# A change to a kernel

A Trainium2 kernel in raw Bass. Each change is traced through the code before it is run; then its result is given, and at the end why.

## The inputs

From the reference program:

~~~python
kernel_name = 'mk_lm_tower_d1_tok_ids768_r4_c7bfab'
~~~

The reference program's inputs, by name, type and shape:

~~~text
x: int32 [32, 128]
mask_BS_i1_0: int32 [32, 128]
pos_BS: int32 [32, 128]
L0_tok_word_emb: float32 [30522, 192]
L0_tok_pos_emb: float32 [128, 192]
L0_tok_type_emb: float32 [2, 192]
L0_tok_gamma: float32 [192]
L0_tok_beta: float32 [192]
L0_attn_Wk: float32 [192, 192]
L0_attn_Wq: float32 [192, 192]
L0_attn_Wv: float32 [192, 192]
L0_ffn_router_w: float32 [8, 192]
L0_ffn_w1: float32 [8, 512, 192]
L0_ffn_w2: float32 [8, 192, 512]
~~~

## The kernel

This version passes the check below. Parts that the changes do not touch are left out, as marked.

~~~python
import concourse.bass as bass
from concourse import mybir
from contextlib import ExitStack
def tower_kernel(nc, ids, pt_rows, word_emb, pos_emb, type_emb, gamma, beta,
                 wq, wk, wv_t, router_t, w1_t, w2_t, out):
    fp32, fp16, bf16, i32, u32 = (mybir.dt.float32, mybir.dt.float16, mybir.dt.bfloat16,
                                  mybir.dt.int32, mybir.dt.uint32)
    ALU = mybir.AluOpType
    ACT = mybir.ActivationFunctionType
    AX = mybir.AxisListType.X
    P = 128
    D = word_emb.shape[1]
    D2 = D - P
    TILES = ids.shape[1]
    TOKENS = TILES * P
    E = router_t.shape[1]
    I = w1_t.shape[1] // E
    IC = I // P
    TOP = 2
    CH = 4
    CHUNKS = TILES // CH
    PAIRS = TILES // 2
# ... lines 23 to 30 left out
    LEAD = 2
    ctx = ExitStack()
    with ctx:
        def sb(name, shape, dt=fp32):
            return ctx.enter_context(nc.sbuf_tensor(name, shape, dt))
        def sem(name):
            return ctx.enter_context(nc.semaphore(name))
        sorted_rows = nc.dram_tensor("sorted_rows", (E * REGION + REST, ROW), fp16, kind="Internal").ap()
        y_rows = nc.dram_tensor("y_rows", (TOP * TOKENS + TRASH, D), fp32, kind="Internal").ap()
        stage = sb("stage", [P, E, 2, I])
        carved = [0]
        def carve(shape, dt=fp32):
            n = 1
            for x in shape:
                n *= x
            words = n if dt == fp32 else n // 2
            at, carved[0] = carved[0], carved[0] + words
            ap = stage[:].rearrange("p e a i -> p (e a i)")[:, at:at + words]
# ... lines 49 to 53 left out
        before = sb("before", [P, P], bf16)
        ones_b = sb("ones_b", [P, P], bf16)
        mean_w = sb("mean_w", [P, P])
        ones_f = sb("ones_f", [P, P])
        part = sb("part", [P, 2])
        part_i = sb("part_i", [P, 2], i32)
# ... lines 60 to 64 left out
        ids_sb = sb("ids_sb", [P, TILES], i32)
# ... lines 66 to 69 left out
        pt_ids = [sb(f"pt_ids{n}", [P, 2, CH * P], i32) for n in range(2)]
# ... lines 71 to 107 left out
        rt_f = sb("rt_f", [P, 2, E])
        rt = sb("rt", [P, 4, E], fp16)
# ... lines 110 to 122 left out
        slot = [sb(f"slot{n}", [P, TOP, CH], i32) for n in range(2)]
        w1 = sb("w1", [P, E, 4, I], fp16)
        w2 = sb("w2", [P, E, IC, 2, D], fp16)
        sq = sb("sq", [P, 3, 16])
        sqs = sb("sqs", [P, 7])
        scale_i = sb("scale_i", [P, 4, 2], i32)
        scale = sb("scale", [P, 8])
        cnt = sb("cnt", [P, E])
        cnt_i = sb("cnt_i", [P, E], i32)
# ... lines 132 to 135 left out
        row_f = sb("row_f", [P, SLOTS])
        e_i = sb("e_i", [P, SLOTS], i32)
        row_i = sb("row_i", [P, SLOTS], i32)
        base_i = sb("base_i", [P, E], i32)
        xin = [carve((ROW,), fp16) for n in range(4)]
        xT = [carve((3, P), fp16) for n in range(2)]
        hs = [carve((I,)) for n in range(2)]
        hT = [carve((2, IC, P), fp16) for n in range(2)]
        y_lo = [carve((D,)) for n in range(2)]
        y_sb = [carve((D,)) for n in range(4)]
        y_to = [sb(f"y_to{n}", [P, 1], i32) for n in range(4)]
        imp = sb("imp", [P, E])
# ... lines 148 to 153 left out
        pads = word_f[:, 0:n_pads].rearrange("p (n r) -> p n r", n=PADS)
        passed = word_f[:, n_pads:n_pads + SLOTS * E].rearrange("p (t e) -> p t e", e=E)
        BACK = 2
# ... lines 157 to 173 stand in the diff
        s_ac2 = sem("scalar_step")
        s_alone = sem("waits_alone")
        s_tab = sem("tables_ready")
        s_wqk, s_wqk_sb = sem("wqk_done"), sem("wqk_ready")
        s_oh, s_emb, s_embadd = sem("onehot_ready"), sem("emb_done"), sem("emb_added")
        s_wv, s_hv, s_coef = sem("word_variances_ready"), sem("h_variances_ready"), sem("coefs_ready")
        s_wg, s_hg, s_bg = sem("word_guesses_ready"), sem("h_guesses_ready"), sem("batch_guesses_ready")
        s_rowvar, s_bv = sem("rowvar_ready"), sem("batch_var_done")
        s_r2v, s_r2 = sem("second_variances_ready"), sem("second_guesses_ready")
        s_r2c, s_x2 = sem("second_coefs_ready"), sem("x2_ready")
        s_eps = sem("eps_ready")
        s_xn, s_xt, s_xtsb = sem("xn_ready"), sem("xnT_done"), sem("xnT_ready")
        s_g, s_gsb, s_v, s_vsb = sem("g_done"), sem("g_ready"), sem("v_done"), sem("v_ready")
        s_s, s_max, s_p = sem("scores_done"), sem("max_ready"), sem("p_ready")
        s_pt_, s_ptsb, s_o, s_res = sem("pT_done"), sem("pT_ready"), sem("o_done"), sem("residual_added")
        s_rows, s_x2t, s_x2tsb, s_lg = sem("rows_ready"), sem("x2T_done"), sem("x2T_ready"), sem("logits_done")
        s_lgx, s_ex, s_mk, s_rk = sem("logits_shifted"), sem("exp_ready"), sem("marks_ready"), sem("ranks_done")
        s_slot = sem("slots_ready")
        s_scat = [sem(f"scattered{n}") for n in range(4)]
        s_sq, s_sqs, s_scale = sem("squares_ready"), sem("squares_summed"), sem("scale_ready")
        s_whi, s_wlo = sem("w_high_ready"), sem("w_low_ready")
        s_base, s_plan, s_pads, s_pad = sem("bases_ready"), sem("plan_ready"), sem("padding_ready"), sem("padding_written")
        s_xin = [sem(f"x_in{n}") for n in range(4)]
        s_xft, s_xftsb, s_h1, s_hs = sem("xT_done"), sem("xT_ready"), sem("h_done"), sem("silu_ready")
        s_ht, s_hi, s_lo = sem("hT_done"), sem("hT_high_ready"), sem("hT_low_ready")
        s_y, s_ylo, s_ysb, s_to = sem("y_done"), sem("y_low_ready"), sem("y_ready"), sem("y_place_ready")
        s_ysc = [sem(f"y_scattered{n}") for n in range(4)]
        s_imp, s_wgt = sem("importance_done"), sem("weights_ready")
        s_back = [sem(f"y_back{n}") for n in range(backs)]
        s_fin = sem("result_ready")
        s_out = [sem(f"result_out{n}") for n in range(4)]
        class Steps:
            def __init__(self, eng, s):
                self.eng, self.s, self.n = eng, s, 0
            def did(self, ins):
                self.n += 1
                ins.then_inc(self.s, 1)
                return self.n
            def wait(self, link=None):
                self.eng.wait_ge(self.s, self.n if link is None else link)
        def alone(eng):
            eng.sem_inc(s_alone, 1)
        def need(eng, s, n):
            if n > 0:
                eng.wait_ge(s, n)
        def mm(out_, lhsT, rhs, start, stop):
            return nc.tensor.matmul(out_, lhsT, rhs, start=start, stop=stop)
# ... lines 221 to 230 left out
        def _(sp):
            sp.dma_start(ids_sb[:], ids).then_inc(s_ids, 16)
            sp.dma_start(tab[:, 0, :], pos_emb).then_inc(s_small, 16)
            sp.wait_ge(s_const, 1)
            for n in range(3):
                sp.dma_start(tab[32 * n:32 * n + 2, 1, :], type_emb).then_inc(s_small, 16)
            def chunk_ids(k):
                need(sp, s_oh, k - 1)
                sp.dma_start(pt_ids[k % 2][:], pt_rows[:, k, :, :].partition_broadcast(P)).then_inc(s_pt[k % 2], 16)
            chunk_ids(0)
            chunk_ids(1)
            sp.dma_start(gb[:, 0, :], gamma.partition_broadcast(P)).then_inc(s_gb, 16)
            sp.dma_start(gb[:, 1, :], beta.partition_broadcast(P)).then_inc(s_gb, 16)
            for dst, src in ((wq_sb, wq), (wk_sb, wk), (wv_sb, wv_t)):
                sp.dma_start(dst[:, 0, :], src[0:P, :]).then_inc(s_attw, 16)
                sp.dma_start(dst[0:D2, 1, :], src[P:D, :]).then_inc(s_attw, 16)
            sp.dma_start(rt_f[:, 0, :], router_t[0:P, :]).then_inc(s_rin, 16)
# ... lines 248 to 256 stand in the diff
            sp.dma_start(stage[:].rearrange("p e a i -> p (e a i)")[:, 0:E * IC * D], w2_t).then_inc(s_w2in, 16)
            sp.wait_ge(s_pads, 1)
            for e in range(E):
                sp.dma_start(sorted_rows[E * REGION + e * P:E * REGION + (e + 1) * P, :], pads[:, E + e, :].bitcast(fp16))\
                  .then_inc(s_pad, 16)
            sp.wait_ge(s_base, 1)
            for e in range(E):
                at = nc.sync.value_load(base_i[0:1, e:e + 1], min_val=0, max_val=E * REGION)
                sp.dma_start(sorted_rows[bass.ds(at, P), :], pads[:, e, :].bitcast(fp16)).then_inc(s_pad, 16)
            sp.wait_ge(s_pad, 2 * E * 16)
            sp.wait_ge(s_plan, 1)
            for n in range(4):
                sp.wait_ge(s_scat[n], 16 * TOP * CH * (CHUNKS // 4))
            with sp.Fori(0, SLOTS // 4) as i:
                for q in range(4):
                    at = nc.sync.value_load(row_i[0:1, bass.ds(i * 4 + q, 1)], min_val=0,
                                            max_val=E * REGION + REST - P)
                    sp.wait_ge(s_xft, i * 4 + (q + 1))
                    sp.wait_ge(s_to, i * 4 + (q + 1))
                    sp.dma_start(xin[q][:], sorted_rows[bass.ds(at, P), :]).then_inc(s_xin[q], 16)
            for q in range(4):
                sp.wait_ge(s_ysc[q], 16 * SLOTS // 4)
            y_v = y_rows[0:TOP * TOKENS, :].rearrange("(b p k) d -> p b (k d)", p=P, k=TOP)
            for g in range(TILES // BACK):
                need(sp, s_fin, g - backs + 1)
                sp.dma_start(back[g % backs].rearrange("p b k d -> p b (k d)"), y_v[:, BACK * g:BACK * (g + 1), :])\
                  .then_inc(s_back[g % backs], 16)
            for g in range(4):
                sp.wait_ge(s_out[g], 16 * TILES // BACK // 4)
        @block.gpsimd
        def _(pool):
# ... lines 288 to 297 left out
            links.did(gp.memset(ones_f[:], 1.0))
# ... lines 299 to 309 left out
            for dst, pat, mult in ((iota_e[:], [[1, E]], 0), (token2[:], [[2 * P, TILES]], 2),
                                   (base[:], [[REGION, E]], 0), (tile_no[:], [[1, SLOTS]], 0)):
                links.did(gp.iota(dst, pat, base=0, channel_multiplier=mult,
                                  allow_small_or_imprecise_dtypes=True))
            links.wait()
# ... lines 315 to 332 stand in the diff
                    links.did(gp.iota(pads[:, :, D + 1], [[TOP * P, PADS]], base=TOP * TOKENS, channel_multiplier=TOP,
                                      allow_small_or_imprecise_dtypes=True))
                    links.wait()
                    gp.nop().then_inc(s_pads, 1)
# ... lines 337 to 341 left out
            with pool.Fori(0, SLOTS // 4) as i:
                for q in range(4):
                    pool.wait_ge(s_ysb, i * 4 + (q + 1 + LEAD))
# ... lines 345 to 348 left out
        def _(pe):
# ... lines 350 to 352 left out
            def multiply_wq_wk():
                pe.wait_ge(s_attw, 6 * 16)
                for m, (lo, n) in enumerate(((0, P), (P, D2))):
                    mm(g[0:n, m * D:(m + 1) * D], wq_sb[:, 0, lo:lo + n], wk_sb[:, 0, :], True, False)
                    last = mm(g[0:n, m * D:(m + 1) * D], wq_sb[0:D2, 1, lo:lo + n], wk_sb[0:D2, 1, :], False, True)
                last.then_inc(s_wqk, 1)
            def embed(k, q):
                if q == 0:
                    pe.wait_ge(s_oh, k + 1)
                need(pe, s_embadd, 2 * k + q)
                for u in range(2):
                    dst = emb[:, u * D:(u + 1) * D]
                    t = slice((2 * q + u) * P, (2 * q + u + 1) * P)
                    for n in range(3):
                        mm(dst, onehot[:, 0, t], tab_p[n][:, 0, :], n == 0, False)
                    last = mm(dst, onehot[:, 1, t], type_p[:], False, True)
                last.then_inc(s_emb, 1)
            def batch_mean(k):
                pe.wait_ge(s_rowvar, k + 1)
                need(pe, s_lgx, k - 5 + 1)
                mm(small[:, AT_BATCH:AT_BATCH + CH], mean_w[:], rowvar[:], True, True).then_inc(s_bv, 1)
# ... lines 374 to 412 left out
            def attend(j):
                par = j % 2
                need(pe, s_res, j)
                if j == 0:
                    pe.wait_ge(s_sqs, 2)
                    mm(o[:, 2 * D:2 * D + 1], ones_f[:], sqs[:, 1:2], True, True)
                pe.wait_ge(s_ptsb, j + 1)
                pe.wait_ge(s_vsb, j + 1)
                for u in range(2):
                    last = mm(o[:, u * D:(u + 1) * D], prT[par][:, u, :], v_sb[par][:, u, :], True, True)
                last.then_inc(s_o, 1)
            x2t = x2t_b[:].bitcast(fp16)
            def transpose_rows(r, q):
                pe.wait_ge(s_rows, r + 1)
                need(pe, s_x2tsb, 2 * r + q)
# ... lines 428 to 433 left out
            def logits(r):
                need(pe, s_slot, r)
                need(pe, s_bg, min(r + 5, CHUNKS))
                for t in range(CH):
                    pe.wait_ge(s_x2tsb, 2 * r + t // 2 + 1)
                    for k, (a, b) in enumerate(((0, 0), (1, 0), (0, 1), (2, 2), (2, 3))):
                        last = mm(small[:, t * E:(t + 1) * E], x2T[:, t, a, :], rt[:, b, :], k == 0, k == 4)
                last.then_inc(s_lg, 1)
            def ranks(r):
                pe.wait_ge(s_mk, r + 1)
                need(pe, s_bg, min(r + 6, CHUNKS))
                at = AT_RANKS
                mm(small[:, at:at + (CH + 1) * E], before[:], marks[:].rearrange("p t e -> p (t e)"), True, False)
                for t in range(CH):
# ... lines 448 to 459 stand in the diff
                    mm(o[:, 2 * D:2 * D + 1], ones_f[:], sqs[:, 2:3], True, True).then_inc(s_sq, 1)
                if pair(j):
                    scores(j)
# ... lines 463 to 468 stand in the diff
                        project(j + 1)
                    if chunk(c - 2):
                        transpose_rows(c - 2, 0)
                    if pair(j):
                        transpose_p(j)
                    if chunk(c - 2):
                        transpose_rows(c - 2, 1)
                    if pair(j + 2):
                        transpose_xn(j + 2)
# ... lines 478 to 489 stand in the diff
                        transpose_p(j)
                    if pair(j + 2):
                        transpose_xn(j + 2)
            pe.wait_ge(s_slot, CHUNKS)
            mm(bank[7][:, 0:TILES * E], ones_f[:], probs[:].rearrange("p t e -> p (t e)"), True, True)\
# ... lines 495 to 497 left out
            for x in (s_xft,):
                pe.sem_inc(x, 4)
            for x in (s_h1, s_ht, s_y):
                pe.sem_inc(x, LEAD)
# ... lines 502 to 507 left out
            def experts(t, q, r):
                fixed = isinstance(t, int)
                if not fixed or 2 <= t <= SLOTS + 1:
                    par = (q - 2) % 2
                    pe.wait_ge(s_hs, t - 2 + 1 + LEAD)
                    pe.wait_ge(s_lo, t - 2 + LEAD - 1)
                    for c in range(IC):
# ... lines 515 to 517 left out
                if fixed and t == 0:
                    loaded[0] = (None,) * 4 + tuple(load_experts(0, 4))
                if fixed and t == SLOTS:
                    loaded[0] = tuple(load_experts(SLOTS - 4, 4)) + (None,) * 4
                if not fixed and q == 0:
                    loaded[0] = tuple(load_experts(r - 4, 8))
                if not fixed or 1 <= t <= SLOTS:
                    e = loaded[0][4 + q - 1]
                    pe.wait_ge(s_xftsb, t + LEAD)
                    pe.wait_ge(s_hs, t - 1 + LEAD - 1)
# ... lines 528 to 531 left out
                if not fixed or t < SLOTS:
                    pe.wait_ge(s_xin[q], r * 4 + 16)
                    pe.wait_ge(s_xftsb, t + LEAD)
# ... lines 535 to 537 left out
                if not fixed or 3 <= t:
                    e = loaded[0][4 + q - 3]
                    par = (q - 3) % 2
                    if fixed and t == 3:
                        pe.wait_ge(s_wlo, 3)
                    pe.wait_ge(s_lo, t - 3 + 1 + LEAD)
                    pe.wait_ge(s_ysb, t - 5 + 1 + LEAD)
# ... lines 545 to 550 left out
            pe.wait_ge(s_wlo, 2)
# ... lines 552 to 554 left out
        def _(dve):
# ... lines 556 to 577 left out
            did(ve.tensor_copy(part[:], part_i[:])); wait()
            ve.nop().then_inc(s_tab, 1)
            dve.wait_ge(s_gb, 32)
            u0, sh = scale_i, 23
            sc = scale[:].bitcast(i32)
            def exponent(dst, src, mul, add):
                did(ve.tensor_scalar(dst, src, mul, add, ALU.mult, ALU.add)); wait()
                did(ve.tensor_scalar(dst, dst, sh, None, ALU.arith_shift_left)); wait()
            def exponent_of(n):
                u = u0[:, n, 0:1]
                did(ve.tensor_copy(sqs[:, 3 + n:4 + n], bank[4][:, 2 * D:2 * D + 1])); wait()
                did(ve.tensor_scalar(u, sqs[:, 3 + n:4 + n].bitcast(i32), 24, None, ALU.logical_shift_right)); wait()
                return u
            def low(dst, src, hi, by):
                return ve.scalar_tensor_tensor(out=dst, in0=src, scalar=by, in1=hi, op0=ALU.mult, op1=ALU.subtract)
            def sum_squares(n, squares, cols):
                dve.wait_ge(s_ac, squares)
                ve.reduce_sum(sqs[:, n:n + 1], sq[:, n, 0:cols], axis=AX).then_inc(s_sqs, 1)
            def w1_scales():
                u = exponent_of(1)
                exponent(sc[:, 0:1], u, -1.0, 202.0)
                exponent(sc[:, 1:2], u, 1.0, 52.0)
                exponent(sc[:, 4:5], u, -1.0, 198.0)
                exponent(sc[:, 5:6], u, 1.0, 56.0)
                ve.nop().then_inc(s_scale, 1)
            def w2_scales():
                u = exponent_of(2)
                exponent(sc[:, 2:3], u, -1.0, 202.0)
                exponent(sc[:, 3:4], u, 1.0, 52.0)
                did(ve.tensor_tensor(scale[:, 6:7], scale[:, 3:4], scale[:, 5:6], ALU.mult)); wait()
                ve.nop().then_inc(s_scale, 1)
            def keep_wqk():
                dve.wait_ge(s_wqk, 1)
                did(ve.tensor_copy(wqk[:, 0, :], bank[1][:, 0:D]))
                did(ve.tensor_copy(wqk[0:D2, 1, :], bank[1][0:D2, D:2 * D])); wait()
                ve.nop().then_inc(s_wqk_sb, 1)
            w2_s = stage[:].rearrange("p e a i -> p (e a i)")[:, 0:E * IC * D].rearrange("p (e c d) -> p e c d", e=E, c=IC)
            def weights(j, part):
                if j == 0 and part == 0:
                    sum_squares(1, 17, 16)
                if W1_HIGH < j <= W1_HIGH + 8 and part % 2 == 0:
                    if part == 0:
                        dve.wait_ge(s_whi, j - W1_HIGH)
                    n = 2 * (j - W1_HIGH - 1) + part // 2
                    e, k = n // 2, n % 2
                    done = did(low(w1[:, e, 2 * k + 1, :], stage[:, e, k, :], w1[:, e, 2 * k, :], scale[:, 0:1]))
                    if n == 15:
                        wait(done)
# ... lines 626 to 646 stand in the diff
                did(ve.tensor_scalar(onehot[:, 0, :], pt_ids[k % 2][:, 0, :], part[:, 0:1], None, ALU.is_equal))
                ve.tensor_scalar(onehot[:, 1, :], pt_ids[k % 2][:, 1, :], part[:, 1:2], None, ALU.is_equal)\
# ... lines 649 to 655 stand in the diff
                return 2 * k + q + 1
            def word_stats(k, q, added):
                dve.wait_ge(s_embadd, added)
# ... lines 659 to 661 left out
            def aggregate(mv, st, done, ready):
# ... lines 663 to 666 left out
                ve.nop().then_inc(ready, 1)
            def gamma_root(k, link, done=None):
                if link == 0:
                    dve.wait_ge(s_wg, k + 1)
                return newton(0, link, mv_w[:, :, 1], 1e-12, done)
            def gamma_part(k, u):
                for t in (2 * u, 2 * u + 1):
                    last = did(ve.scalar_tensor_tensor(out=word[:, CH * k + t, :], in0=word[:, CH * k + t, :],
                                                       scalar=mv_w[:, t, 0:1], in1=gb[:, 0, :],
                                                       op0=ALU.subtract, op1=ALU.mult))
                return last
            def beta_part(k, u, done):
                wait(done)
                for t in (2 * u, 2 * u + 1):
                    last = did(ve.scalar_tensor_tensor(out=h[:, CH * k + t, :], in0=word[:, CH * k + t, :],
                                                       scalar=root[:, 0, t:t + 1], in1=gb[:, 1, :],
                                                       op0=ALU.mult, op1=ALU.add))
# ... lines 684 to 689 left out
            def row_variance(k, link, done=None):
# ... lines 691 to 696 left out
                ve.tensor_tensor(rowvar[:], root_t[:, 1, :], mv_h[:, :, 1], ALU.mult).then_inc(s_rowvar, 1)
            def coefs(k, link, done=None):
# ... lines 699 to 714 left out
                ve.scalar_tensor_tensor(out=shift1[:, tiles], in0=mv_h[:, :, 0], scalar=-1.0, in1=coef1[:, tiles],
                                        op0=ALU.mult, op1=ALU.mult).then_inc(s_coef, 1)
            def row_max(j):
                dve.wait_ge(s_s, j + 1)
                need(dve, s_p, j - 1)
                ve.tensor_reduce(nmax[j % 2][:], bank[3][:, 0:2 * P].rearrange("p (u k) -> p u k", u=2),
                                 axis=AX, op=ALU.max, negate=True).then_inc(s_max, 1)
# ... lines 722 to 735 left out
            def residual_stats(j, done):
                wait(done)
                ve.nop().then_inc(s_res, 1)
# ... lines 739 to 746 left out
            def residual_end(j, done):
                if j % 2:
                    wait(done)
                    ve.nop().then_inc(s_r2v, 1)
            def second_coefs(r, link, done=None):
# ... lines 752 to 757 left out
                ve.scalar_tensor_tensor(out=shift2[:], in0=m[:, :, 0], scalar=-1.0, in1=root[:, 3, :],
                                        op0=ALU.mult, op1=ALU.mult).then_inc(s_r2c, 1)
            segs = ((0, P, 0, P), (P, D, 2 * P, 2 * P + D2))
            def row_parts(r):
# ... lines 762 to 771 left out
                ve.nop().then_inc(s_rows, 1)
# ... lines 773 to 780 left out
            def choose(r, link, done=None):
                tiles = slice(CH * r, CH * (r + 1))
                if link == 0:
                    dve.wait_ge(s_ex, r + 1)
                    return did(ve.reduce_sum(esum[:], lg[:], axis=AX))
                wait(done)
                if link == 1:
                    return did(ve.reciprocal(lmax[:], esum[:]))
                if link == 2:
                    return did(ve.tensor_tensor(probs[:, tiles, :], lg[:], lmax[:].unsqueeze(2).to_broadcast([P, CH, E]),
                                                ALU.mult))
                if link == 3:
                    for t in range(CH):
                        last = did(ve.max(top8[:, t, :], probs[:, CH * r + t, :]))
                    return last
                if link == 4:
                    for t in range(CH):
                        last = did(ve.max_index(idx8[:, t, :], top8[:, t, :], probs[:, CH * r + t, :]))
                    return last
                if link == 5:
                    return did(ve.tensor_copy(idxf[:], idx8[:, :, 0:TOP]))
                if link == 6:
                    for k in range(TOP):
                        did(ve.tensor_tensor(picked[:, k, tiles, :], iota_e[:].unsqueeze(1).to_broadcast([P, CH, E]),
                                             idxf[:, :, k:k + 1].to_broadcast([P, CH, E]), ALU.is_equal))
                    meta = rows[r % 4][:].bitcast(fp32)
                    did(ve.tensor_copy(meta[:, :, D], idxf[:, :, 0]))
                    did(ve.tensor_copy(meta[:, :, D + 1], token2[:, tiles]))
                    return did(ve.tensor_copy(top_p[:, :, tiles].rearrange("p k t -> p t k"), top8[:, :, 0:TOP]))
                ve.tensor_tensor(marks[:, 0:CH, :], picked[:, 0, tiles, :], picked[:, 1, tiles, :], ALU.add)\
                    .then_inc(s_mk, 1)
            def find_places(r, link, done=None):
                tiles = slice(CH * r, CH * (r + 1))
                rk = bank[7][:, AT_RANKS:AT_RANKS + (CH + 1) * E].rearrange("p (t e) -> p t e", e=E)
                if link == 0:
                    dve.wait_ge(s_rk, r + 1)
                    return did(ve.tensor_tensor(place[:], rk[:, 0:CH, :], base[:].unsqueeze(1).to_broadcast([P, CH, E]),
                                                ALU.add))
                wait(done)
                if link == 1:
                    for k in range(TOP):
                        did(ve.tensor_tensor(place_k[:, k, :, :], place[:], picked[:, k, tiles, :], ALU.mult))
                    return did(ve.tensor_tensor(base[:], base[:], rk[:, CH, :], ALU.add))
                if link == 2:
                    return did(ve.reduce_sum(slot_f[:], place_k[:], axis=AX))
# ... lines 826 to 836 stand in the diff
                if batch: at_v = row_variance(c + 2, 1, at_v)
                if router: at_c = choose(c - 3, 2, at_c)
                if batch: row_variance(c + 2, 2, at_v)
                if norm: at_g = gamma_root(c + 3, 0)
                if router: at_c = choose(c - 3, 3, at_c)
                if norm: at_g = gamma_root(c + 3, 1, at_g)
                if router: at_c = choose(c - 3, 4, at_c)
                if norm: at_g = gamma_root(c + 3, 2, at_g)
                if router: at_c = choose(c - 3, 5, at_c)
                if attn: at_r = invert(j - 1)
                weights(j, 0)
                if router: at_c = choose(c - 3, 6, at_c)
                if attn: at_r = residual(j - 1, at_r)
                if router: choose(c - 3, 7, at_c)
                if norm: gamma_part(c + 3, 0)
                if attn: at_r = residual_stats(j - 1, at_r)
                if norm: gamma_end[0] = gamma_part(c + 3, 1)
                if attn: at_r = residual_aggr(j - 1, at_r)
                if embed: added = add_words(c + 4, 0)
                weights(j, 1)
                if attn: residual_end(j - 1, at_r)
                if embed: word_stats(c + 4, 0, added)
                weights(j, 2)
                if pair(j + 1):
                    row_max(j + 1)
# ... lines 862 to 868 stand in the diff
                if norm: at_b1 = beta_part(c + 3, 1, at_b0)
                if second: at_2 = second_coefs(c - 1, 2, at_2)
                if attn: at_r = invert(j - 1)
                if norm: h_stats(c + 3, 0, at_b0)
                if second: second_coefs(c - 1, 3, at_2)
                if batch: at_k = coefs(c + 2, 0)
                if norm: at_h = h_stats(c + 3, 1, at_b1)
                if batch: at_k = coefs(c + 2, 1, at_k)
                if places: at_f = find_places(c - 3, 0)
                if batch: at_k = coefs(c + 2, 2, at_k)
                if places: at_f = find_places(c - 3, 1, at_f)
# ... lines 880 to 885 stand in the diff
                if attn: at_r = residual_stats(j - 1, at_r)
                if norm:
                    need(dve, s_coef, c + 3)
                    aggregate(mv_h, st_h, at_h, s_hv)
                if attn: at_r = residual_aggr(j - 1, at_r)
                weights(j, 1)
                if embed: added = add_words(c + 4, 1)
                if attn: residual_end(j - 1, at_r)
# ... lines 894 to 913 stand in the diff
                    odd_step(j, j // 2)
            wait()
            did(ve.tensor_copy(base_i[:], base[:])); wait()
            ve.nop().then_inc(s_base, 1)
            did(ve.tensor_scalar(cnt[:], iota_e[:], float(-REGION), float(P - 1), ALU.mult, ALU.add)); wait()
# ... lines 919 to 921 left out
            did(ve.tensor_tensor(upto[:], upto[:], tiles_e[:].unsqueeze(1).to_broadcast([P, E, E]), ALU.mult))
            did(ve.tensor_scalar(jump[:], tiles_e[:], float(-P), float(REGION), ALU.mult, ALU.add)); wait()
# ... lines 924 to 928 left out
            did(ve.tensor_tensor(passed, passed, jump[:].unsqueeze(1).to_broadcast([P, SLOTS, E]), ALU.mult)); wait()
            did(ve.tensor_copy(e_i[:], e_f[:]))
            did(ve.reduce_sum(row_f[:], passed, axis=AX)); wait()
# ... lines 932 to 937 stand in the diff
            wait(done)
            ve.nop().then_inc(s_wlo, 1)
            dve.wait_ge(s_imp, 1)
            did(ve.tensor_reduce(imp[:], bank[7][:, 0:TILES * E].rearrange("p (t e) -> p e t", e=E),
                                 axis=AX, op=ALU.add)); wait()
            did(ve.tensor_scalar(imp[:], imp[:], -1.0, 1.0 - 0.9, ALU.add, ALU.mult)); wait()
            did(ve.tensor_scalar(imp[:], imp[:], 1.0, 0.01, ALU.add, ALU.add)); wait()
            for k in range(TOP):
                did(ve.tensor_tensor(bal[:, k], picked[:, k], imp[:].unsqueeze(1).to_broadcast([P, TILES, E]), ALU.mult))
            wait()
            did(ve.reduce_sum(wgt[:], bal[:], axis=AX)); wait()
            did(ve.reciprocal(wgt[:], wgt[:])); wait()
            did(ve.tensor_tensor(wgt[:], wgt[:], top_p[:], ALU.mult)); wait()
# ... lines 951 to 959 stand in the diff
                    m = (q - 3) % 4
                    dve.wait_ge(s_y, t - 3 + 1 + LEAD)
                    dve.wait_ge(s_ylo, t - 3 + 1)
                    ve.scalar_tensor_tensor(out=y_sb[m][:], in0=bank[5 + m % 2][:, 0:D], scalar=scale[:, 6:7],
                                            in1=y_lo[m % 2][:], op0=ALU.mult, op1=ALU.add).then_inc(s_ysb, 1)
                if not fixed or t < SLOTS:
# ... lines 966 to 968 left out
                    ve.tensor_scalar(y_to[q][:], meta[:, D:D + 1], e_f[:, bass.ds(t, 1)], meta[:, D + 1:D + 2],
                                     ALU.not_equal, ALU.add).then_inc(s_to, 1)
                if not fixed or 1 <= t <= SLOTS:
                    par = (q - 1) % 2
                    dve.wait_ge(s_hi, t)
                    ve.scalar_tensor_tensor(out=hT[par][:, 1, :, :], in0=bank[3 + par][:].rearrange("p (c k) -> p c k", c=IC),
                                            scalar=scale[:, 4:5], in1=hT[par][:, 0, :, :],
                                            op0=ALU.mult, op1=ALU.subtract).then_inc(s_lo, 1)
            run_experts(dve, experts)
            for g in range(TILES // BACK):
                dve.wait_ge(s_back[g % backs], 16 * (g // backs + 1))
                done = [None] * BACK
                for k in range(TOP):
                    for u in range(BACK):
# ... lines 983 to 985 left out
                        done[u] = did(ve.scalar_tensor_tensor(out=h[:, t, :], in0=back[g % backs][:, u, k, :],
                                                              scalar=wgt[:, k, t:t + 1], in1=h[:, t, :],
                                                              op0=ALU.mult, op1=ALU.add))
                wait()
                ve.nop().then_inc(s_fin, 1)
        @block.scalar
        def _(act):
# ... lines 993 to 1021 left out
            def keep_xnT(j):
# ... lines 1023 to 1026 left out
                ac.copy(xnT[j % 2][0:D2, 1, :], bank[0][0:D2, 2 * P:4 * P]).then_inc(s_xtsb, 1)
            def keep_g(j):
# ... lines 1029 to 1031 left out
                ac.copy(gT[j % 2][0:D2, 1, :], bank[1][0:D2, 2 * P:4 * P]).then_inc(s_gsb, 1)
# ... lines 1033 to 1036 left out
            def softmax(j):
# ... lines 1038 to 1040 left out
                need(act, s_res, j - 1)
# ... lines 1042 to 1045 left out
            def keep_pT(j):
                act.wait_ge(s_pt_, j + 1)
                need(act, s_o, j - 1)
                ac.copy(prT[j % 2][:].rearrange("p u k -> p (u k)"), bank[3][:, 2 * P:4 * P]).then_inc(s_ptsb, 1)
            def second_norm(r):
                act.wait_ge(s_r2c, r + 1)
                need(act, s_rows, r)
# ... lines 1053 to 1056 left out
            def keep_x2T(r, q):
                need(act, s_lg, r)
# ... lines 1059 to 1061 left out
            def exp_logits(r):
                act.wait_ge(s_lgx, r + 1)
                ac.activation(lg[:], lg[:], ACT.Exp, scale=scale[:, 7:8]).then_inc(s_ex, 1)
            w2_s = stage[:].rearrange("p e a i -> p (e a i)")[:, 0:E * IC * D].rearrange("p (e c d) -> p e c d", e=E, c=IC)
            def square_w1(n):
                square_room(1 + n)
                ac.activation(junk[(1 + n) % 2], stage[:, n // 2, n % 2, :], ACT.Square,
                              accum_out=sq[:, 1, n:n + 1]).then_inc(s_ac, 1)
            def square_w2(n):
                square_room(17 + n)
                ac.activation(junk[(17 + n) % 2][:, 0:2 * D].rearrange("p (c d) -> p c d", c=2),
                              w2_s[:, n // 2, 2 * (n % 2):2 * (n % 2) + 2], ACT.Square,
# ... lines 1074 to 1080 stand in the diff
                    act.wait_ge(s_scale, 1)
                    for k in range(2):
# ... lines 1083 to 1091 stand in the diff
            act.wait_ge(s_rin, 48)
            ac.activation(junk[0][:, 0:2 * E], rt_f[:].rearrange("p a e -> p (a e)"), ACT.Square,
                          accum_out=sq[:, 0, 0:1]).then_inc(s_ac, 1)
            for j in STEPS:
                c = j // 2
                if pair(j):
                    softmax(j)
                if j % 2 == 0:
                    if chunk(c + 3):
# ... lines 1101 to 1107 stand in the diff
                    keep_v(j + 1)
                if pair(j + 2):
                    normalise(j + 2)
                if j % 2 == 0:
                    if chunk(c - 2):
                        keep_x2T(c - 2, 0)
                if pair(j):
                    keep_pT(j)
                if j % 2 == 0 and chunk(c - 2):
                    keep_x2T(c - 2, 1)
                if pair(j + 2):
# ... lines 1119 to 1124 stand in the diff
                    else:
                        second_norm(c - 1)
                weights(j)
# ... lines 1128 to 1131 left out
            for x in (s_xftsb, s_hs):
                act.sem_inc(x, LEAD)
            def experts(t, q, r):
                fixed = isinstance(t, int)
                if not fixed or 1 <= t <= SLOTS:
                    par = (q - 1) % 2
                    act.wait_ge(s_h1, t + LEAD)
                    act.wait_ge(s_ht, t - 1 + LEAD - 1)
                    ac.activation(hs[par][:], bank[1 + par][:], ACT.Silu, scale=scale[:, 1:2]).then_inc(s_hs, 1)
                if not fixed or t < SLOTS:
                    act.wait_ge(s_xft, t + 1 + 4)
                    act.wait_ge(s_h1, t + 1)
                    ac.copy(xT[q % 2][:].rearrange("p k t -> p (k t)"), bank[0][:].bitcast(fp16)[:, 0:3 * P])\
                      .then_inc(s_xftsb, 1)
                if not fixed or t >= 3:
                    par = (q - 3) % 2
                    act.wait_ge(s_y, t - 3 + 1 + LEAD)
                    act.wait_ge(s_ysb, t - 5 + 1 + LEAD)
                    ac.activation(y_lo[par][:], bank[5 + par][:, D:2 * D], ACT.Copy, scale=scale[:, 6:7]).then_inc(s_ylo, 1)
                if not fixed or 1 <= t <= SLOTS:
                    par = (q - 1) % 2
                    act.wait_ge(s_ht, t + LEAD)
# ... lines 1154 to 1164 left out
def kernel(x, mask_BS_i1_0, pos_BS, L0_tok_word_emb, L0_tok_pos_emb, L0_tok_type_emb, L0_tok_gamma,
# ... lines 1166 to 1169 left out
    B, S = x.shape
    E, I, D = L0_ffn_w1.shape
# ... lines 1172 to 1196 left out
~~~

## The check

Each version is built for the chip and then run in the instruction-level simulator with its race detector on. The run must end, and the outputs must be finite and agree with the reference within bounds. A version can fail by a data race, a semaphore race, a deadlock, NaN or inf, wrong values, a read of memory that it has not written, or a refusal by the build. The simulator fills memory that was never written with NaN and refuses most reads of bytes that still belong to an earlier tile.

## Change 1, to the kernel above

~~~diff
--- before.py
+++ after.py
@@ -157,17 +157,22 @@
         backs = TILES // (TOP * BACK)
         back = [word[:, TOP * BACK * n:TOP * BACK * (n + 1), :].rearrange("p (b k) d -> p b k d", k=TOP)
                 for n in range(backs)]
-        STEPS = range(-8, PAIRS + 6)
+        STEPS = range(-8, PAIRS + 5)
         def chunk(k):
             return 0 <= k < CHUNKS
         def pair(j):
             return 0 <= j < PAIRS
-        W1_HIGH, W2_SQUARES, W2_SUM = 2, 12, 17
+        def late(r):
+            return CHUNKS - 3 <= r < CHUNKS
+        def early(r):
+            return 0 <= r < CHUNKS - 3
+        W1_HIGH, W2_SQUARES, W2_SUM = 2, (12, 13, 14, 17), 18
+        ROUTER_SUM = -2
         AT_RANKS, AT_BATCH = CH * E, (2 * CH + 1) * E
         bank = [ctx.enter_context(nc.psum_tensor(f"bank{n}", [P, 512], fp32)) for n in range(8)]
         s_ids, s_small, s_attw, s_gb = sem("ids_in"), sem("small_in"), sem("attn_w_in"), sem("gb_in")
         s_w1in, s_w2in, s_rin = sem("w1_in"), sem("w2_in"), sem("router_in")
-        s_word = [sem(f"words_in{n}") for n in range(2)]
+        s_word = [sem(f"words_in{n}") for n in range(4)]
         s_pt = [sem(f"pt_ids_in{n}") for n in range(2)]
         s_const = sem("const_ready")
         s_vc, s_ac, s_gc = sem("vector_step"), sem("squares_done"), sem("gpsimd_step")
@@ -248,9 +253,10 @@
             sp.dma_start(rt_f[0:D2, 1, :], router_t[P:D, :]).then_inc(s_rin, 16)
             sp.dma_start(rt_f[D2:P, 1, :], router_t[P:D, :]).then_inc(s_rin, 16)
             w1_v = w1_t.rearrange("d (e i) -> d e i", e=E)
-            sp.dma_start(stage[:, :, 0, :], w1_v[0:P, :, :]).then_inc(s_w1in, 16)
-            sp.dma_start(stage[0:D2, :, 1, :], w1_v[P:D, :, :]).then_inc(s_w1in, 16)
-            sp.dma_start(stage[D2:P, :, 1, :], w1_v[P:D, :, :]).then_inc(s_w1in, 16)
+            for e in range(0, E, 2):
+                sp.dma_start(stage[:, e:e + 2, 0, :], w1_v[0:P, e:e + 2, :]).then_inc(s_w1in, 16)
+                sp.dma_start(stage[0:D2, e:e + 2, 1, :], w1_v[P:D, e:e + 2, :]).then_inc(s_w1in, 16)
+                sp.dma_start(stage[D2:P, e:e + 2, 1, :], w1_v[P:D, e:e + 2, :]).then_inc(s_w1in, 16)
             for k in range(2, CHUNKS):
                 chunk_ids(k)
             sp.wait_ge(s_wlo, 2)
@@ -315,18 +321,18 @@
             gp.nop().then_inc(s_const, 1)
             pool.wait_ge(s_ids, 16)
             def words(c):
-                need(pool, s_word[c % 2], 16 * CH * (c // 2))
+                need(pool, s_word[c % 4], 16 * CH * (c // 4))
                 for t in range(c * CH, (c + 1) * CH):
                     gp.indirect_dma_start(word[:, t, :], None, word_emb,
                                           bass.IndirectOffsetOnAxis(ids_sb[:, t:t + 1], 0))\
-                      .then_inc(s_word[c % 2], 16)
+                      .then_inc(s_word[c % 4], 16)
             words(0)
             words(1)
             for c in range(2, CHUNKS):
                 words(c)
             for r in range(CHUNKS):
                 n = r % 4
-                if r == CHUNKS - 4:
+                if r == CHUNKS - 5:
                     pool.wait_ge(s_rowvar, CHUNKS)
                     links.did(gp.memset(pads, 0.0))
                     links.wait()
@@ -448,12 +454,13 @@
                     last = mm(small[:, at + (t + 1) * E:at + (CH + 1) * E], ones_b[:],
                               marks[:, t:t + 1, :].to_broadcast([P, CH - t, E]), False, t == CH - 1)
                 last.then_inc(s_rk, 1)
-            pe.wait_ge(s_sqs, 1)
-            mm(o[:, 2 * D:2 * D + 1], ones_f[:], sqs[:, 0:1], True, True).then_inc(s_sq, 1)
             for j in STEPS:
                 c = j // 2
                 if j == -3:
                     multiply_wq_wk()
+                if j == ROUTER_SUM:
+                    pe.wait_ge(s_sqs, 1)
+                    mm(o[:, 2 * D:2 * D + 1], ones_f[:], sqs[:, 0:1], True, True).then_inc(s_sq, 1)
                 if j == W2_SUM:
                     pe.wait_ge(s_sqs, 3)
                     need(pe, s_res, PAIRS)
@@ -463,6 +470,8 @@
                 if pair(j - 1):
                     attend(j - 1)
                 if j % 2 == 0:
+                    if late(c - 3):
+                        ranks(c - 3)
                     if chunk(c + 4):
                         embed(c + 4, 0)
                     if pair(j + 1):
@@ -478,12 +487,12 @@
                     if chunk(c + 2):
                         batch_mean(c + 2)
                 else:
-                    if chunk(c - 3):
+                    if early(c - 3):
                         ranks(c - 3)
+                    if chunk(c + 4):
+                        embed(c + 4, 1)
                     if pair(j + 1):
                         project(j + 1)
-                    if chunk(c + 4):
-                        embed(c + 4, 1)
                     if chunk(c - 2):
                         logits(c - 2)
                     if pair(j):
@@ -626,21 +635,21 @@
                         ve.nop().then_inc(s_wlo, 1)
                 if j == W2_SUM - 1 and part == 3:
                     sum_squares(2, 33, 16)
-                if j == W2_SUM and part == 0:
+                if j == W2_SUM and part == 3:
                     dve.wait_ge(s_sq, 2)
                     w2_scales()
-            sum_squares(0, 1, 1)
-            dve.wait_ge(s_sq, 1)
-            u = exponent_of(0)
-            exponent(sqs[:, 6:7].bitcast(i32), u, -1.0, 202.0)
-            exponent(sc[:, 7:8], u, 1.0, 52.0)
-            for k in range(2):
-                did(ve.tensor_scalar(rt[:, 2 * k, :], rt_f[:, k, :], sqs[:, 6:7], None, ALU.mult))
-            wait()
-            for k in range(2):
-                did(low(rt[:, 2 * k + 1, :], rt_f[:, k, :], rt[:, 2 * k, :], sqs[:, 6:7]))
-            wait()
-            ve.nop().then_inc(s_wlo, 1)
+            def router_parts():
+                dve.wait_ge(s_sq, 1)
+                u = exponent_of(0)
+                exponent(sqs[:, 6:7].bitcast(i32), u, -1.0, 202.0)
+                exponent(sc[:, 7:8], u, 1.0, 52.0)
+                for k in range(2):
+                    did(ve.tensor_scalar(rt[:, 2 * k, :], rt_f[:, k, :], sqs[:, 6:7], None, ALU.mult))
+                wait()
+                for k in range(2):
+                    did(low(rt[:, 2 * k + 1, :], rt_f[:, k, :], rt[:, 2 * k, :], sqs[:, 6:7]))
+                wait()
+                ve.nop().then_inc(s_wlo, 1)
             def one_hots(k):
                 need(dve, s_emb, 2 * k)
                 dve.wait_ge(s_pt[k % 2], 16 * (k // 2 + 1))
@@ -649,7 +658,7 @@
                     .then_inc(s_oh, 1)
             def add_words(k, q):
                 t = CH * k + 2 * q
-                dve.wait_ge(s_word[k % 2], 16 * CH * (k // 2 + 1))
+                dve.wait_ge(s_word[k % 4], 16 * CH * (k // 4 + 1))
                 dve.wait_ge(s_emb, 2 * k + q + 1)
                 ve.tensor_tensor(word[:, t:t + 2, :], word[:, t:t + 2, :],
                                  bank[5][:, 0:2 * D].rearrange("p (u d) -> p u d", u=2), ALU.add).then_inc(s_embadd, 1)
@@ -826,11 +835,16 @@
                 need(dve, s_scat[(r - 2) % 4], 16 * TOP * CH * ((r - 2) // 4 + 1))
                 ve.tensor_copy(slot[r % 2][:], slot_f[:]).then_inc(s_slot, 1)
             def even_step(j, c):
-                router, attn, batch, norm, embed = chunk(c - 3), pair(j - 1), chunk(c + 2), chunk(c + 3), chunk(c + 4)
+                router, attn, batch, norm, embed = early(c - 3), pair(j - 1), chunk(c + 2), chunk(c + 3), chunk(c + 4)
                 last_pair = j == PAIRS
                 if last_pair: at_r = residual_aggr(j - 1, residual_stats(j - 1, residual(j - 1, invert(j - 1))))
                 if last_pair: residual_end(j - 1, at_r)
                 attn = attn and not last_pair
+                if late(c - 3):
+                    at_f = find_places(c - 3, 0)
+                    at_f = find_places(c - 3, 1, at_f)
+                    at_f = find_places(c - 3, 2, at_f)
+                    find_places(c - 3, 3, at_f)
                 if router: at_c = choose(c - 3, 0)
                 if batch: at_v = row_variance(c + 2, 0)
                 if router: at_c = choose(c - 3, 1, at_c)
@@ -862,7 +876,7 @@
                 weights(j, 3)
             def odd_step(j, c):
                 second, attn, batch, norm, embed = chunk(c - 1), pair(j - 1), chunk(c + 2), chunk(c + 3), chunk(c + 4)
-                places, router = chunk(c - 3), chunk(c - 2)
+                places, router = early(c - 3), chunk(c - 2)
                 if second: at_2 = second_coefs(c - 1, 0)
                 if norm: at_b0 = beta_part(c + 3, 0, gamma_end[0])
                 if second: at_2 = second_coefs(c - 1, 1, at_2)
@@ -880,6 +894,7 @@
                 if batch: at_k = coefs(c + 2, 3, at_k)
                 if places: at_f = find_places(c - 3, 2, at_f)
                 if batch: coefs(c + 2, 4, at_k)
+                if chunk(c + 5): one_hots(c + 5)
                 if attn: at_r = residual(j - 1, at_r)
                 if places: find_places(c - 3, 3, at_f)
                 weights(j, 0)
@@ -894,20 +909,26 @@
                 if router: at_l = shift_logits(c - 2, 0)
                 if embed: at_e = word_stats(c + 4, 1, added)
                 if router: shift_logits(c - 2, 1, at_l)
+                if pair(j + 1): row_max(j + 1)
                 if embed: aggregate(mv_w, st_w, at_e, s_wv)
-                if chunk(c + 5):
-                    one_hots(c + 5)
                 weights(j, 2)
-                if pair(j + 1):
-                    row_max(j + 1)
+                if late(c - 2):
+                    at_c = choose(c - 2, 0)
+                    for link in range(1, 7):
+                        at_c = choose(c - 2, link, at_c)
+                    choose(c - 2, 7, at_c)
                 if second:
                     row_parts(c - 1)
                 weights(j, 3)
             one_hots(0)
             gamma_end = [None]
             for j in STEPS:
-                if j == -3:
+                if j == ROUTER_SUM - 1:
+                    sum_squares(0, 1, 1)
+                if j == -2:
                     keep_wqk()
+                if j == ROUTER_SUM + 1:
+                    router_parts()
                 if j % 2 == 0:
                     even_step(j, j // 2)
                 else:
@@ -932,6 +953,9 @@
             did(ve.scalar_tensor_tensor(out=row_i[:], in0=tile_no[:], scalar=float(P), in1=row_f[:],
                                         op0=ALU.mult, op1=ALU.add)); wait()
             ve.nop().then_inc(s_plan, 1)
+            dve.sem_inc(s_lo, LEAD)
+            dve.sem_inc(s_ysb, LEAD)
+            dve.sem_inc(s_to, 4)
             for e in range(E):
                 dve.wait_ge(s_whi, 8 + e + 1)
                 done = did(low(w2[:, e, :, 1, :], w2_s[:, e], w2[:, e, :, 0, :], scale[:, 2:3]))
@@ -951,9 +975,6 @@
             did(ve.tensor_tensor(wsum[:], wgt[:, 0, :], wgt[:, 1, :], ALU.add)); wait()
             did(ve.reciprocal(wsum[:], wsum[:])); wait()
             did(ve.tensor_tensor(wgt[:], wgt[:], wsum[:].unsqueeze(1).to_broadcast([P, TOP, TILES]), ALU.mult)); wait()
-            dve.sem_inc(s_lo, LEAD)
-            dve.sem_inc(s_ysb, LEAD)
-            dve.sem_inc(s_to, 4)
             def experts(t, q, r):
                 fixed = isinstance(t, int)
                 if not fixed or t >= 3:
@@ -1074,7 +1095,7 @@
                               accum_out=sq[:, 2, n:n + 1]).then_inc(s_ac, 1)
             def weights(j):
                 if -4 <= j < 0:
-                    act.wait_ge(s_w1in, 48)
+                    act.wait_ge(s_w1in, 48 * E // 2)
                     for n in range(4 * (j + 4), 4 * (j + 5)):
                         square_w1(n)
                 if W1_HIGH <= j < W1_HIGH + 8:
@@ -1083,9 +1104,10 @@
                         e = j - W1_HIGH
                         last = ac.activation(w1[:, e, 2 * k, :], stage[:, e, k, :], ACT.Copy, scale=scale[:, 0:1])
                     last.then_inc(s_whi, 1)
-                if W2_SQUARES <= j < W2_SQUARES + 4:
+                if j in W2_SQUARES:
                     act.wait_ge(s_w2in, 16)
-                    for n in range(4 * (j - W2_SQUARES), 4 * (j - W2_SQUARES + 1)):
+                    n0 = 4 * W2_SQUARES.index(j)
+                    for n in range(n0, n0 + 4):
                         square_w2(n)
             nc.scalar.preload_act_table_set("natural_log_exp_and_others")
             act.wait_ge(s_eps, 2)
@@ -1101,7 +1123,7 @@
                         embedding_guess(c + 3)
                     if chunk(c + 2):
                         first_guess(c + 2)
-                    if chunk(c - 3):
+                    if early(c - 3):
                         exp_logits(c - 3)
                 if pair(j + 1):
                     keep_g(j + 1)
@@ -1119,6 +1141,8 @@
                     keep_xnT(j + 2)
                 if j % 2 == 0 and chunk(c + 2):
                     batch_guess(c + 2)
+                if j % 2 and late(c - 2):
+                    exp_logits(c - 2)
                 if chunk(c - 1):
                     if j % 2 == 0:
                         second_guess(c - 1)
~~~

### Trace

1. Hunks in order.
- STEPS ends at PAIRS+5. `late`/`early` split the chunks. W2_SQUARES becomes (12,13,14,17), W2_SUM 18, ROUTER_SUM -2. `s_word` grows to four semaphores.
- SP: the w1 load into `stage` is cut into expert pairs on `s_w1in`.
- Pool: `words` uses `c % 4`; the `pads` memset moves to r == CHUNKS-5.
- PE: the router-sum matmul (bank 4) moves to j = -2; late `ranks` (bank 7) moves to the start of even steps; `embed(c+4,1)` goes before `project`.
- DVE: W2 scales move to part 3; `router_parts` becomes a function at j = -1; `add_words` uses `k % 4`; `find_places`/`choose` are moved for late chunks; `one_hots` and `row_max` come earlier; `keep_wqk` moves to j = -2.
- DVE: `sem_inc` of `s_lo`, `s_ysb`, `s_to` moves above the w2 low loop.
- ACT: wait count on `s_w1in`, list of square steps, late `exp_logits`.

2. w1 load count. `for e in range(0, E, 2)` issues 3 DMAs per pair, so 16·3·E/2 = 24E. ACT waits `48 * E // 2` = 24E. The last increment is needed, so every slice has landed. Closed.

3. Word semaphores. Chunk c increments `s_word[c % 4]` four times by 16 (CH = 4). The reader waits `16 * CH * (k // 4 + 1)`: k=0 gives 64 on semaphore 0, k=5 gives 128 on semaphore 1. `words(4)` first needs 64 on semaphore 0, so two chunks never share a semaphore in flight. Closed.

4. Router sum. ACT increments `s_ac` to 1 before its steps. DVE at j = -3 sums to make `s_sqs` 1; PE at j = -2 writes bank 4 column 2D and makes `s_sq` 1; DVE at j = -1 reads it. Could `attend(0)` overwrite bank 4 while DVE reads? It has `pe.wait_ge(s_sqs, 2)`, produced in `weights(0, 0)`, after `exponent_of(0)` and its `wait()`. `s_wlo` still counts router 1, w1 2, w2 3. The first use of `rt` is `logits(0)` at j=5, behind `s_x2tsb`, which descends from DVE's later `s_rows`. Closed.

5. `keep_wqk` at j = -2 waits `s_wqk`, raised at PE j = -3. `project(0)` is at PE j = -1; its own waits are left out. No cycle shows in the printed lines.

6. `one_hots(c+5)` earlier: it needs `s_emb` ≥ 2(c+5), meaning `embed(c+4,1)` finished. That needs `s_embadd` 2(c+4)+1, from `add_words(c+4,0)` in the preceding even step. PE places that embed before `project` and after early `ranks(c-3)`, whose `s_mk` comes from the even step. No deadlock, and `onehot` is rewritten only after its readers. `row_max(j+1)` needs `scores(j+1)`, at the start of PE step j+1; PE's odd step needs nothing that now sits after `row_max` on DVE.

7. Late chunks, with CHUNKS = 8 and PAIRS = 16 as an example. r = 5, 6, 7 are chosen at j = 15, 17, 19 and ranked and placed at j = 16, 18, 20; STEPS ends at 20. `exp_logits(5)` at ACT j=15 follows `shift_logits(5)` on DVE. Does `choose(5,7)` overwrite `marks` under `ranks(4)`? `find_places(4,0)` in the same odd step has already waited `s_rk`. Is bank 7 safe at `logits(6)`? `need(pe, s_slot, r)` requires `find_places(5)` finished. Closed.

8. W2 squares. Four steps of four give `s_ac` = 1+16+16 = 33 at j=17; DVE waits 33 at j=17 part 3, PE multiplies at j=18, DVE scales at j=18 part 3. The `pads` memset at r=3 still waits `s_rowvar` = CHUNKS, which needs only steps whose scatters are older than chunk 3. Closed.

9. The moved credits. Before, `dve.sem_inc(s_to, 4)` stood after the loop over e that reads `w2_s[:, e]`, after its `wait(done)` and after the weights. Now it stands right after `s_plan`, before the loop. What did it hold back? SP has `sp.wait_ge(s_xft, i * 4 + (q + 1))` and `sp.wait_ge(s_to, i * 4 + (q + 1))`, then `sp.dma_start(xin[q][:], ...)`. For i=0 both thresholds run 1 to 4, and the initial credits alone meet them.

10. Where is `xin`? `xin = [carve((ROW,), fp16) ...]`, and `carve` takes `stage[:].rearrange(...)[:, at:at + words]` with `carved = [0]`. The w2 source is `stage[...][:, 0:E * IC * D]`. No printed carve precedes `xin`. The row holds at least D+2 fp32 words, as `meta[:, D + 1]` shows, so xin[0] covers words from 0. Expert 0 of `w2_s` covers words 0 to IC·D-1. The two share bytes.

11. Is the load ordered after DVE's read by something else? SP's waits before the loop are `s_const` 1, `s_oh` in `chunk_ids`, `s_wlo` 2 (w1 low), `s_pads`, `s_base`, `s_pad`, `s_plan` and `s_scat`. All concern earlier work; none follows `low(w2[:, e, :, 1, :], w2_s[:, e], ...)`, which signals only through `s_wlo` 3. The `s_xft` credit comes from PE after `pe.wait_ge(s_slot, CHUNKS)`; lines 495 to 497 before it are left out. PE's own printed waits are `s_wlo` 2 before running the experts and `s_wlo` 3 only at t == 3, after the first loads. So printed code shows no path from DVE's w2 read to the DMA write.

12. Further trips. DVE's loop waits `s_whi` 8+e+1, meaning ACT's high copy, behind the scale; so the read may start late, while SP needs only the plan, padding and scatters. ACT then copies into `xT`, and `hs` follows, both carved from `stage`, with DVE possibly still reading higher experts. ACT's own reads precede its own writes in its queue, but that does not hold DVE. DMA side and engine side are separate, and here only a semaphore can order SP's load after DVE's read; the Trainium skill's architecture page treats unsynchronised access to one memory as a real hazard.

13. The `s_ysb` and `s_lo` credits only feed expert-phase waits; `s_lo` 1 at t=2 also passes early, widening the same exposure. No semaphore race appears, since DVE alone raises them, with each `sem_inc` ahead of its compute increments.

14. Weighing: counts, late chunks and router move hold together. The early `s_to` credit removes the only printed order between reading w2 in `stage` and loading `xin` over it. The forecast is a data race on `stage`, with the remaining doubt resting on the left-out PE lines.

Verdict before the run: it fails with a data race (chance of passing: 22 in 100).

### Result

The version failed with a data race.

~~~text
RaceCondition: Single-core race (core 0)
WRITE(stage) without proper synchronization with prior op READ(stage) which is DVE instruction #795, but this WRITE is only synchronized with DVE instructions through #794. The current op is SDMA packets on HWDGE queue of SP (qSPDynamicHW) engines 0,1,2,3,4,5,6,7,8,9,10,11,12,13,14,15 (#53 on engine 0).
Prior Instruction I-3926 : DVE TensorScalarPtr wait:S[w_high_ready]>=9 out=[dt.float16@w2_set+192:[[12288, 128], [384, 4], [1, 192]]] in=[dt.float32@stage_set:[[8192, 128], [1, 768]], dt.float32@scale_set+2:[[8, 128], [1, 1]], dt.float16@w2_set:[[12288, 128], [384, 4], [1, 192]]] op0=AluOpType.mult reverse0=False op1=AluOpType.subtract reverse1=False apply_transpose=False is_tensor_scalar_addr=False is_scalar_tensor_tensor=True is_tensor_tensor_scan=False negate_second_output=False  update:S[vector_step]++1
Current Instruction I-253 :  SP DMACopy out=[dt.float16@stage_set:[[16384, 128], [1, 388]], R64[SP_bcreg0_lo:SP_bcreg0_hi]] in=[dt.float16@sorted_rows_set:R[SP_tmp_251][[388, 128], [1, 388]], R64[SP_bcreg0_lo:SP_bcreg0_hi]] queue=qSPDynamicHW mode=Copy oob_is_err=True cce_op=AluOpType.bypass single_packet=False ant_dge_precooked=True  update:S[x_in0]+=16
~~~

## Trying a fix

Steps 9 to 11 found it: DVE #795, waiting `w_high_ready` >= 9, is expert 0's `w2_s` read; SP's `x_in0` write is synchronized only through #794. The early `dve.sem_inc(s_to, 4)` must follow `wait(done)`; the other two credits admit no load.

~~~diff
--- before.py
+++ after.py
@@ -956,5 +956,4 @@
             dve.sem_inc(s_lo, LEAD)
             dve.sem_inc(s_ysb, LEAD)
-            dve.sem_inc(s_to, 4)
             for e in range(E):
                 dve.wait_ge(s_whi, 8 + e + 1)
@@ -962,4 +961,5 @@
             wait(done)
             ve.nop().then_inc(s_wlo, 1)
+            dve.sem_inc(s_to, 4)
             dve.wait_ge(s_imp, 1)
             did(ve.tensor_reduce(imp[:], bank[7][:, 0:TILES * E].rearrange("p (t e) -> p e t", e=E),
~~~

SP's first four loads now wait for a credit issued after DVE has finished all eight `w2_s` reads, which themselves waited for ACT's high copies. Later writes to `xT`, `hs` and `hT` descend from those loads. The count of 4 is unchanged, and DVE's loop needs nothing from the experts, so no deadlock is added. The risk left is a fault in the moved late chunks or in buffers of left-out lines that the importance arithmetic still uses. Chance of passing: 85 in 100.

The patched version passed the check.

The run confirms that the credit's place was the fault, though the patched version was not run on a chip. The patch cures it: `s_to` is raised after `wait(done)`, yet still ahead of the importance arithmetic. It gives up the overlap of the first `xin` loads with the w2 low loop. An `sp.wait_ge(s_wlo, 3)` before SP's expert loop would be another place to mend.

## Why change 1 failed

The deciding rule, from the Trainium skill's architecture overview, is that the engines run independently and only semaphores order them, so a DMA that SP issues needs one as well. Before the change the credit's place in DVE's program protected the lines: it came after `wait(done)`, so a load admitted by it came after the w2 reads. A chip is open to the same overwrite, which could give wrong low weights.

The trace in hindsight. Steps 9 to 11 decided it, and they hold. The message settles two doubts that rested on left-out lines: `xin` does start at word 0 of `stage`, and the unseen PE lines supply no order. Step 7's CHUNKS = 8 was an assumed example.

Step 12's further exposure was not reported. The patched version keeps `s_lo` and `s_ysb` early and passes, because the waits of PE and ACT that these credits alone meet stand behind the first loads, which the late `s_to` credit holds. This does not contradict step 13, which speaks of the version where `s_to` is early too. The late-chunk order and the router move also stayed and did not fail.

To carry over. When a change raises initial semaphore credits earlier, list every read and write that stood before their old position and now stands after the new one, and check whether any access that the credits admit, by a DMA or an engine, conflicts with one of them on the same bytes. If so, and the two keep sharing those bytes, they need an order again, for example the credit back at its old position or a wait on another semaphore.
